# A change to a kernel

A Trainium2 kernel in raw Bass. Each change is traced through the code before it is run; then its result is given, and at the end why.

## The inputs

From the reference program:

~~~python
kernel_name = 'mk_perceiver_d1_seqx_r4_c587e0'
~~~

The reference program's inputs, by name, type and shape:

~~~text
x: float32 [4, 256, 256]
ctx_1024: float32 [4, 4096, 256]
L0_xattn_w_sim: float32 [768]
L0_xattn_b_sim: float32 [1]
L0_xattn_W_qv: float32 [1024, 256]
L0_xattn_b_qv: float32 [256]
L0_attn_Wq: float32 [256, 1024]
L0_attn_Wkv: float32 [256, 2048]
L0_attn_Wo: float32 [1024, 256]
L0_attn_bo: float32 [256]
L0_attn_rel_emb: float32 [32, 16]
L0_ffn_proj_w: float32 [8, 256]
L0_ffn_proj_b: float32 [8]
L0_ffn_expert_bias: float32 [8]
L0_ffn_fc1_w: float32 [8, 512, 256]
L0_ffn_fc1_b: float32 [8, 512]
L0_ffn_fc2_w: float32 [8, 256, 512]
L0_ffn_fc2_b: float32 [8, 256]
L0_ffn_sh1_w: float32 [1024, 256]
L0_ffn_sh1_b: float32 [1024]
L0_ffn_sh2_w: float32 [256, 1024]
L0_ffn_sh2_b: float32 [256]
~~~

## The kernel

This version passes the check below. Parts that the changes do not touch are left out, as marked.

~~~python
from contextlib import ExitStack
import numpy as np
import concourse.bass as bass
from concourse import mybir
F32 = mybir.dt.float32
R32 = mybir.dt.float32r
U32 = mybir.dt.uint32
ALU = mybir.AluOpType
ACT = mybir.ActivationFunctionType
AX = mybir.AxisListType
RMAX = bass.bass_isa.ReduceOp.max
RADD = bass.bass_isa.ReduceOp.add
P = 128
B, N, D = 4, 256, 256
TOK = B * N
TT = TOK // P
IT = N // P
KT = D // P
S_CTX = 4096
SET = 1024
CS = S_CTX // SET
JR = SET // P
HALF = SET // 2
EPS = 1e-5
SLOTS = 2 * IT * CS
H, DH = 16, 64
HD = H * DH
PAIRS = H // 2
BUCKETS, SPAN = 32, 512
E, EH, SH = 8, 512, 1024
CAP = -(-TOK * 2 * 5 // (E * 4))
GW = 2 * N - P
def wait_at(eng, sem, base, per, const, least=0):
    if isinstance(base, int):
        if base * per + const > 0:
            eng.wait_ge(sem, base * per + const)
    else:
        assert least * per + const > 0
        eng.wait_ge(sem, base * per + const)
def carry(eng, passed):
    eng.sem_inc(passed, 1)
class Mem:
    def __init__(self, nc, ctx, stage):
        self.nc, self.ctx, self.stage, self.sems = nc, ctx, stage, []
    def sb(self, name, shape, dt=F32):
        return self.ctx.enter_context(self.nc.sbuf_tensor(f"{self.stage}_{name}", shape, dt))
    def psum(self, name, shape, dt=F32):
        return self.ctx.enter_context(self.nc.psum_tensor(f"{self.stage}_{name}", shape, dt))
    def sem(self, name):
        self.sems.append(self.nc.alloc_semaphore(f"{self.stage}_{name}"))
        return self.sems[-1]
def three_passes(pe, out, lhs, rhs, start, stop):
    pe.matmul(out, lhs[0], rhs[0], start=start, stop=False)
    pe.matmul(out, lhs[0], rhs[1], start=False, stop=False)
    return pe.matmul(out, lhs[1], rhs[0], start=False, stop=stop)
def stage_norm1(nc, g, dram):
    with ExitStack() as ctx:
        m = Mem(nc, ctx, "norm1")
        pT = [m.psum(f"pT{i}", [P, KT, N]) for i in range(B)]
        stats = m.sb("stats", [P, TT, 6])
        mv = m.sb("mv", [P, TT, 2])
# ... lines 62 to 76 stand in the diff
                for i in range(2):
                    sp.dma_start(g.x[:, 4 * i:4 * i + 4, :],
                                 dram["x"].rearrange("b (t p) d -> p (b t) d", p=P)[:, 4 * i:4 * i + 4, :]).then_inc(x_in[i], 16)
                sp.dma_start(g.rawT[0][:, :, :], dram["ctxT"][0]).then_inc(g.T_in[0], 16)
# ... lines 81 to 88 stand in the diff
            @block.gpsimd
            def _(pool):
                pool.memset(g.ident[:, :], 0.0).then_inc(ident_ok, 1)
                pool.memset(neghalf[:, :], -0.5).then_inc(half_ok, 1)
                pool.wait_ge(ident_ok, 1)
                pool.affine_select(out=g.ident[:, :], in_=g.ident[:, :], compare_op=ALU.not_equal, fill=1.0,
                                   base=0, pattern=[[-1, P]], channel_multiplier=1).then_inc(ident_ok, 1)
                pool.wait_ge(half_ok, 1)
                pool.wait_ge(var_ok, 1)
                pool.tensor_tensor(rstd[:, :], var[:, :], neghalf[:, :], ALU.pow).then_inc(rstd_ok, 1)
                for half in range(2):
                    pool.wait_ge(g.cTh_ok, half + 1)
                    cols = slice(half * HALF, (half + 1) * HALF)
                    pool.tensor_tensor(g.cT[0][1][:, :, cols], g.rawT[0][:, :, cols], g.cT[0][0][:, :, cols].bitcast(F32),
                                       ALU.subtract).then_inc(g.cTl_ok, 1)
            @block.vector
            def _(dve):
                for t in range(TT):
                    if t % 4 == 0:
                        dve.wait_ge(x_in[t // 4], 16)
                    dve.bn_stats(stats[:, t, :], g.x[:, t, :]).then_inc(stats_ok, 1)
                for t in range(TT):
                    dve.wait_ge(stats_ok, t + 1)
                    dve.bn_aggr(mv[:, t, :], stats[:, t, :]).then_inc(mv_ok, 1)
                dve.wait_ge(mv_ok, TT)
                dve.tensor_scalar(var[:, :], mv[:, :, 1], EPS, None, ALU.add).then_inc(var_ok, 1)
                dve.wait_ge(rstd_ok, 1)
# ... lines 116 to 127 stand in the diff
                pe.wait_ge(rel_in, 16)
                pe.matmul(pB[0:H, :], rel[:, :], onehot[:, :], start=True, stop=True).then_inc(table_done, 1)
                pe.wait_ge(ident_ok, 2)
                for b in range(B):
                    pe.wait_ge(e_ok, IT * (b + 1))
                    for k in range(KT):
                        for t in range(IT):
                            last = pe.transpose(pT[b][:, k, t * P:(t + 1) * P],
                                                g.e[:, b * IT + t, k * P:(k + 1) * P], g.ident[:, :])
                    last.then_inc(turned, 1)
            @block.scalar
            def _(act):
                act.wait_ge(table_done, 1)
                act.mul(g.table[:, :], pB[0:H, :], DH ** 0.5).then_inc(g.table_ok, 1)
                act.wait_ge(g.T_in[0], 16)
                for half in range(2):
                    cols = slice(half * HALF, (half + 1) * HALF)
                    act.activation(g.cT[0][0][:, :, cols], g.rawT[0][:, :, cols], ACT.Copy).then_inc(g.cTh_ok, 1)
                for b in range(B):
                    act.wait_ge(turned, b + 1)
                    act.activation(g.eT[:, b, :, :], pT[b][:, :, :], ACT.Copy).then_inc(eT_ok, 1)
        g.used.append(m)
def stage_cross(nc, g, dram):
    with ExitStack() as ctx:
        m = Mem(nc, ctx, "cross")
        pS = m.psum("pS", [P, IT, SET])
        pT = [m.psum(f"pT{i}", [P, 4, P]) for i in range(2)]
        pO = [m.psum(f"pO{i}", [P, 512]) for i in range(IT)]
        rawT, rawN, cT = g.rawT, g.rawN, g.cT
        cN = [(m.sb(f"cNh{i}", [P, JR, D], R32), m.sb(f"cNl{i}", [P, JR, D], R32)) for i in range(2)]
        prob = [m.sb(f"prob{i}", [P, IT, SET]) for i in range(2)]
# ... lines 159 to 164 stand in the diff
        part = m.sb("part", [P, IT, CS, D])
        below, w8, wl, wn = (m.sb(n, [P, IT, CS]) for n in ("below", "w8", "wl", "wn"))
# ... lines 167 to 173 stand in the diff
        def passes(slot):
            def run(eng):
                for k in range(PRO):
                    slot(0, k, False)
                with eng.Fori(0, B - 1) as b:
                    for k in range(PRO, PRO + SLOTS):
                        slot(b, k, False)
                for k in range(PRO, PRO + SLOTS):
                    slot(B - 1, k, True)
            return run
        with nc.Block() as block:
            @block.sync
            def _(sp):
                with sp.Fori(0, B * CS // 2 - 1) as pair:
                    for i in range(2):
                        sp.wait_ge(s["cTl_ok"], pair * 4 + 2 * i + 2)
                        carry(sp, g.sp_passed)
                        sp.dma_start(rawT[i][:, :, :], dram["ctxT"][pair * 2 + (i + 2)]).then_inc(T_in[i], 16)
                        sp.wait_ge(s["cNl_ok"], pair * 4 + 2 * i + 2)
                        carry(sp, g.sp_passed)
                        sp.dma_start(rawN[i][:, :, :], dram["ctxN"][pair * 2 + (i + 2)]).then_inc(N_in[i], 16)
                sp.dma_start(g.wqv[:, :, :], dram["wqv"]).then_inc(g.wqv_in, 16)
                sp.wait_ge(g.table_ok, 1)
                sp.dma_start(dram["bias_table"].rearrange("q h (r c) -> (q h) r c", c=SPAN),
                             g.table[:, :].unsqueeze(1).broadcast_to([H, P, SPAN])).then_inc(g.table_out, 16)
                sp.wait_ge(g.table_out, 16)
            @block.tensor
            def _(pe):
                def slot(b, k, last_batch):
                    if k >= 4 and k - 4 < 2 * SLOTS:
                        u = k - 4
                        st, it, half = u // 4, u % 4 // 2, u % 2
                        if not (last_batch and u >= SLOTS):
                            wait_at(pe, s["exp_ok"], b, SLOTS // 2, u // 2 + 1)
                            wait_at(pe, s["ptl_ok"], b, SLOTS, u - 1)
                            for r in range(4):
                                c0 = (half * 4 + r) * P
                                mm = pe.transpose(pT[u % 2][:, r, :], prob[st % 2][:, it, c0:c0 + P], g.ident[:, :])
                            mm.then_inc(s["turned"], 1)
                    if k >= 5 and not (last_batch and k - 5 >= SLOTS):
                        v = k - 5
                        st, it, half = v // 4, v % 4 // 2, v % 2
                        wait_at(pe, s["ptl_ok"], b, SLOTS, v + 1)
                        if it == 0:
                            wait_at(pe, s["cNl_ok"], b, 2 * CS, 2 * st + half + 1)
                        if half == 0:
                            wait_at(pe, s["part_ok"], b, SLOTS // 2, v // 2 - 1)
                        for r in range(4):
                            mm = three_passes(pe, pO[it][:, 0:D], [x[:, r, :] for x in pt[v % 2]],
                                              [x[:, half * 4 + r, :] for x in cN[st % 2]],
                                              half == 0 and r == 0, half == 1 and r == 3)
                        mm.then_inc(s["multiplied"], 1)
                    if not (last_batch and k >= SLOTS):
                        st, it, half = k // 4, k % 4 // 2, k % 2
                        if k % SLOTS == 0:
                            wait_at(pe, s["ql_ok"], b, 1, k // SLOTS + 1)
                        if it == 0:
                            wait_at(pe, s["cTl_ok"], b, 2 * CS, 2 * st + half + 1)
                        if half == 0:
                            wait_at(pe, s["exp_ok"], b, SLOTS // 2, k // 2 - 1)
                        for kt in range(KT):
                            mm = three_passes(pe, pS[:, it, half * HALF:(half + 1) * HALF],
# ... lines 236 to 241 left out
            def _(act):
# ... lines 243 to 259 left out
                def slot(b, k, last_batch):
                    if k == SLOTS and not last_batch:
                        high_of_q(b, 1)
                    if k >= 4 and not (last_batch and k - 4 >= SLOTS):
                        u = k - 4
                        wait_at(act, s["turned"], b, SLOTS, u + 1)
                        wait_at(act, s["multiplied"], b, SLOTS, u - 1)
                        act.activation(pt[u % 2][0][:, :, :], pT[u % 2][:, :, :], ACT.Copy).then_inc(s["pth_ok"], 1)
                    if k >= 2 and k % 2 == 0 and not (last_batch and k - 2 >= SLOTS):
# ... lines 269 to 271 left out
                        wait_at(act, s["turned"], b, SLOTS, max(2 * n - 6, 0))
# ... lines 273 to 310 left out
            def _(dve):
                def make_q(b, nxt):
                    if nxt:
                        wait_at(dve, s["ql_ok"], b, 1, nxt)
                    for kt in range(KT):
                        ins = dve.tensor_scalar(q_raw[:, kt, :], g.eT[:, b + nxt, kt, :], g.wcol[:, kt, 2:3],
                                                g.wcol[:, kt, 1:2], ALU.mult, ALU.add)
                    ins.then_inc(s["q_raw_ok"], 1)
                def low_of_q(b, nxt):
                    wait_at(dve, s["qh_ok"], b, 1, nxt + 1)
                    dve.tensor_tensor(q[1][:, :, :], q_raw[:, :, :], q[0][:, :, :].bitcast(F32),
                                      ALU.subtract).then_inc(s["ql_ok"], 1)
                def join(b, part_no):
                    def link(ins, step):
                        ins.then_inc(s["join"], 1)
                        wait_at(dve, s["join"], b, JOIN, step)
                    cols = bass.ds(b * (IT * CS), IT * CS)
                    if part_no == -2:
                        top = g.rowmax[:, bass.ds(b * IT, IT)]
                        mx = maxes[:, cols].rearrange("p (t c) -> p t c", c=CS)
                        link(dve.tensor_reduce(top, mx, AX.X, ALU.max), 1)
                        dve.tensor_tensor(below[:, :, :], mx, top.unsqueeze(2).broadcast_to([P, IT, CS]),
                                          ALU.subtract).then_inc(s["below_ok"], 1)
                    elif part_no == -1:
                        wait_at(dve, s["w8_ok"], b, 1, 1)
                        link(dve.tensor_tensor(wl[:, :, :], w8[:, :, :],
                                               sums[:, cols].rearrange("p (t c) -> p t c", c=CS), ALU.mult), 2)
                        link(dve.tensor_reduce(total[:, :], wl[:, :, :], AX.X, ALU.add), 3)
                        link(dve.reciprocal(rtotal[:, :], total[:, :]), 4)
                        link(dve.tensor_tensor(wn[:, :, :], w8[:, :, :],
                                               rtotal[:, :].unsqueeze(2).broadcast_to([P, IT, CS]), ALU.mult), 5)
                    else:
                        c = part_no
                        for it in range(IT):
                            acc = g.hq[:, b * IT + it, :]
                            if c == 0:
                                ins = dve.tensor_scalar(acc, part[:, it, c, :], wn[:, it, c:c + 1], None, ALU.mult)
                            else:
                                ins = dve.scalar_tensor_tensor(out=acc, in0=part[:, it, c, :], scalar=wn[:, it, c:c + 1],
                                                               in1=acc, op0=ALU.mult, op1=ALU.add)
                        link(ins, 6 + c)
                JOIN = 5 + CS
                def slot(b, k, last_batch):
                    if k == SLOTS and not last_batch:
                        low_of_q(b, 1)
                    if k == SLOTS - 1 and not last_batch:
                        make_q(b, 1)
                    if k >= 4 and not (last_batch and k - 4 >= SLOTS):
                        u = k - 4
                        wait_at(dve, s["pth_ok"], b, SLOTS, u + 1)
                        dve.tensor_tensor(pt[u % 2][1][:, :, :], pT[u % 2][:, :, :], pt[u % 2][0][:, :, :].bitcast(F32),
                                          ALU.subtract).then_inc(s["ptl_ok"], 1)
                    if k == SLOTS + 7:
                        join(b, -1)
                        join(b, 0)
                    if k > SLOTS + 7:
                        join(b, k - (SLOTS + 7))
                    if k >= 2 and k % 2 == 0 and not (last_batch and k - 2 >= SLOTS):
                        n = (k - 2) // 2
                        st, it = n // 2, n % 2
                        wait_at(dve, s["scored"], b, SLOTS, 2 * n + 2)
                        col = (b + st // CS) * (IT * CS) + (it * CS + st % CS)
                        dve.reduce_max(maxes[:, bass.ds(col, 1)], pS[:, it, :], AX.X).then_inc(s["maxed"], 1)
                        wait_at(dve, s["maxed"], b, SLOTS // 2, n + 1)
                        dve.tensor_scalar(negmax[:, bass.ds(col, 1)], maxes[:, bass.ds(col, 1)], -1.0, None,
                                          ALU.mult).then_inc(s["neg_ok"], 1)
                    if k >= 7 and k % 2 == 1 and not (last_batch and k - 6 >= SLOTS):
                        n = (k - 7) // 2
                        st, it = n // 2 % CS, n % 2
                        wait_at(dve, s["multiplied"], b, SLOTS, 2 * n + 2)
                        dve.tensor_copy(part[:, it, st, :], pO[it][:, 0:D]).then_inc(s["part_ok"], 1)
                    if k == SLOTS + 6:
                        wait_at(dve, s["part_ok"], b, SLOTS // 2, SLOTS // 2 - 1)
# ... lines 384 to 389 stand in the diff
    with ExitStack() as ctx:
        m = Mem(nc, ctx, "mix")
        pX = [m.psum(f"pX{i}", [P, 512]) for i in range(IT)]
        pC = m.psum("pC", [P, 512])
        pN = m.psum("pN", [P, B, KT, N])
        wm = (m.sb("wmh", [P, 2 * KT, D], R32), m.sb("wml", [P, 2 * KT, D], R32))
        w14_raw = m.sb("w14_raw", [P, B, KT, D])
        w14 = (m.sb("w14h", [P, B, KT, D], R32), m.sb("w14l", [P, B, KT, D], R32))
        eTs = (m.sb("eTh", [P, B, KT, N], R32), m.sb("eTl", [P, B, KT, N], R32))
        hqT = (m.sb("hqTh", [P, B, KT, N], R32), m.sb("hqTl", [P, B, KT, N], R32))
        eh_raw = m.sb("eh_raw", [P, B, KT, N])
        eh = (m.sb("ehh", [P, B, KT, N], R32), m.sb("ehl", [P, B, KT, N], R32))
        bq = m.sb("bq", [P, D])
        rm, rmall, below, wx, wxall, wnorm = (m.sb(n, [P, TT]) for n in ("rm", "rmall", "below", "wx", "wxall", "wnorm"))
        bmax, bsum, brec = (m.sb(n, [P, B]) for n in ("bmax", "bsum", "brec"))
        hcT = m.sb("hcT", [P, KT, B])
        stats, mv = m.sb("stats", [P, TT, 6]), m.sb("mv", [P, TT, 2])
        var, rstd, neghalf = m.sb("var", [P, TT]), m.sb("rstd", [P, TT]), m.sb("neghalf", [P, TT])
        n2 = m.sb("n2", [P, TT, D])
        names = ("bq_in", "x_ok", "wmh_ok", "wml_ok", "rm_ok", "rmall_ok", "below_ok", "wx_ok", "wxall_ok", "chain",
                 "wnorm_ok", "hc_done", "hcT_ok", "turned", "hqTh_ok", "hqTl_ok", "eTh_ok", "eTl_ok", "eh_raw_ok",
                 "ehh_ok", "ehl_ok", "w14_raw_ok", "w14h_ok", "w14l_ok", "mixed", "x1_ok", "half_ok", "stats_ok",
                 "mv_ok", "var_ok", "rstd_ok", "n2_ok", "n2_turned", "nTh_ok", "nTl_ok")
        s = {n: m.sem(n) for n in names}
        with nc.Block() as block:
            @block.sync
            def _(sp):
                sp.dma_start(bq[:, :], dram["b_qv"][None, :].broadcast_to([P, D])).then_inc(s["bq_in"], 16)
            @block.gpsimd
            def _(pool):
                pool.wait_ge(s["rm_ok"], 1)
                pool.partition_all_reduce(rmall[:, :], rm[:, :], P, RMAX).then_inc(s["rmall_ok"], 1)
                pool.memset(neghalf[:, :], -0.5).then_inc(s["half_ok"], 1)
                pool.wait_ge(s["wx_ok"], 1)
                pool.partition_all_reduce(wxall[:, :], wx[:, :], P, RADD).then_inc(s["wxall_ok"], 1)
                pool.wait_ge(s["bq_in"], 16)
                pool.tensor_tensor(g.x[:, :, :], g.x[:, :, :], bq[:, :].unsqueeze(1).broadcast_to([P, TT, D]),
                                   ALU.add).then_inc(s["x_ok"], 1)
                for b in range(B):
                    pool.wait_ge(s["eTh_ok"], b + 1)
                    pool.tensor_tensor(eTs[1][:, b, :, :], g.eT[:, b, :, :], eTs[0][:, b, :, :].bitcast(F32),
                                       ALU.subtract).then_inc(s["eTl_ok"], 1)
                pool.wait_ge(s["half_ok"], 1)
                for b in range(B):
                    pool.wait_ge(s["w14h_ok"], b + 1)
                    pool.tensor_tensor(w14[1][:, b, :, :], w14_raw[:, b, :, :], w14[0][:, b, :, :].bitcast(F32),
                                       ALU.subtract).then_inc(s["w14l_ok"], 1)
                for b in range(B):
                    tiles = slice(b * IT, (b + 1) * IT)
                    pool.wait_ge(s["var_ok"], b + 1)
                    pool.tensor_tensor(rstd[:, tiles], var[:, tiles], neghalf[:, tiles], ALU.pow).then_inc(s["rstd_ok"], 1)
            @block.tensor
            def _(pe):
                def turn(src, b, done):
                    for kt in range(KT):
                        for it in range(IT):
                            mm = pe.transpose(pN[:, b, kt, it * P:(it + 1) * P],
                                              src[:, b * IT + it, kt * P:(kt + 1) * P], g.ident[:, :])
                    mm.then_inc(done, 1)
                def mix_hq(b, it):
                    tok = slice(it * P, (it + 1) * P)
                    if it == 0:
                        if b:
# ... lines 453 to 471 left out
                turn(g.hq, 0, s["turned"])
                turn(g.hq, 1, s["turned"])
# ... lines 474 to 481 left out
                turn(g.hq, 2, s["turned"])
                turn(g.hq, 3, s["turned"])
# ... lines 484 to 494 left out
            def _(act):
# ... lines 496 to 499 left out
                for b in range(B):
                    act.activation(eTs[0][:, b, :, :], g.eT[:, b, :, :], ACT.Copy).then_inc(s["eTh_ok"], 1)
                    act.wait_ge(s["turned"], b + 1)
# ... lines 503 to 514 left out
            def _(dve):
# ... lines 516 to 520 left out
                dve.scalar_tensor_tensor(out=rm[:, :], in0=g.rowmax[:, :], scalar=g.bsim[:, 0:1], in1=g.ew1[:, :],
                                         op0=ALU.add, op1=ALU.add).then_inc(s["rm_ok"], 1)
                dve.wait_ge(s["rmall_ok"], 1)
                pairs = lambda a: a[:, :].rearrange("p (b t) -> p b t", t=IT)
                over = lambda a: a[:, :].unsqueeze(2).broadcast_to([P, B, IT])
# ... lines 526 to 528 left out
                link(dve.tensor_reduce(bsum[:, :], pairs(wxall), AX.X, ALU.add))
                link(dve.reciprocal(brec[:, :], bsum[:, :]))
                dve.tensor_tensor(pairs(wnorm), pairs(wx), over(brec), ALU.mult).then_inc(s["wnorm_ok"], 1)
# ... lines 532 to 534 left out
                def hq_parts(b):
# ... lines 536 to 538 left out
                    dve.tensor_tensor(eh_raw[:, b, :, :], pN[:, b, :, :], g.eT[:, b, :, :], ALU.mult).then_inc(s["eh_raw_ok"], 1)
# ... lines 540 to 543 left out
                def weights(b):
                    for kt in range(KT):
                        ins = dve.scalar_tensor_tensor(out=w14_raw[:, b, kt, :], in0=g.wqv[:, 3 * KT + kt, :],
                                                       scalar=hcT[:, kt, b:b + 1], in1=g.wqv[:, kt, :],
                                                       op0=ALU.mult, op1=ALU.add)
                    ins.then_inc(s["w14_raw_ok"], 1)
                def normalise(b):
                    for it in range(IT):
                        dve.wait_ge(s["mixed"], b * IT + it + 1)
                        tile = g.x[:, b * IT + it, :]
                        dve.tensor_tensor(tile, tile, pX[it][:, 0:D], ALU.add).then_inc(s["x1_ok"], 1)
# ... lines 555 to 562 left out
                    dve.tensor_scalar(var[:, b * IT:(b + 1) * IT], mv[:, b * IT:(b + 1) * IT, 1], EPS, None,
                                      ALU.add).then_inc(s["var_ok"], 1)
                    dve.wait_ge(s["rstd_ok"], b + 1)
                    for t in tiles:
                        dve.tensor_scalar(n2[:, t, :], g.x[:, t, :], mv[:, t, 0:1], rstd[:, t:t + 1],
                                          ALU.subtract, ALU.mult).then_inc(s["n2_ok"], 1)
# ... lines 569 to 593 left out
def stage_values(nc, g, dram):
    with ExitStack() as ctx:
# ... lines 596 to 601 left out
        s = {n: m.sem(n) for n in names}
        wv_in = [m.sem(f"wv_in{i}") for i in range(2)]
        with nc.Block() as block:
            @block.sync
            def _(sp):
# ... lines 607 to 609 left out
                sp.dma_start(bo[:, :], dram["bo"][None, :].broadcast_to([P, D])).then_inc(s["bo_in"], 16)
# ... lines 611 to 649 left out
            def _(pool):
                pool.wait_ge(s["bo_in"], 16)
                pool.tensor_tensor(g.x[:, :, :], g.x[:, :, :], bo[:, :].unsqueeze(1).broadcast_to([P, TT, D]),
                                   ALU.add).then_inc(s["bo_ok"], 1)
        g.used.append(m)
def stage_heads(nc, g, dram):
    with ExitStack() as ctx:
# ... lines 657 to 668 left out
        names = ("wqkh_ok", "wqkl_ok", "projected", "qkh_ok", "qkl_ok", "vh_ok", "vl_ok", "scored", "biased", "exp_ok",
                 "recip_ok", "norm_ok", "turned", "pth_ok", "ptl_ok", "multiplied", "oh_ok", "ol_ok")
        s = {n: m.sem(n) for n in names}
        bias_in = [m.sem(f"bias_in{i}") for i in range(2)]
# ... lines 673 to 684 left out
        with nc.Block() as block:
# ... lines 686 to 704 left out
            def _(pe):
# ... lines 706 to 713 left out
                def slot(i, k, last):
# ... lines 715 to 725 left out
                    if k >= 2 and not (last and k - 2 >= UB):
# ... lines 727 to 734 left out
                        mm.then_inc(s["turned"], 1)
# ... lines 736 to 756 left out
            def _(act):
# ... lines 758 to 771 left out
                def slot(i, k, last):
# ... lines 773 to 784 left out
                    if k >= 2 and not (last and k - 2 >= UB):
                        u = k - 2
                        wait_at(act, s["turned"], i, UB, u + 1)
# ... lines 788 to 806 left out
            def _(pool):
# ... lines 808 to 817 left out
                def slot(i, k, last):
                    if k >= 1 and not (last and k - 1 >= UB):
# ... lines 820 to 822 left out
                        for a in range(2 * IT):
                            ins = pool.tensor_scalar(prob[u % 2][:, a, :], prob[u % 2][:, a, :],
                                                     recip[:, u % 2, a:a + 1], 1.0, ALU.mult, ALU.mult)
# ... lines 826 to 835 left out
            def _(dve):
# ... lines 837 to 841 left out
                def slot(i, k, last):
                    if k >= 1 and not (last and (k - 1) // B + 1 >= 2):
                        low_of_qk(i, (k - 1) // B + 1, (k - 1) % B)
                    if not (last and k >= UB):
                        pair, par = k // B, k // B % 2
                        wait_at(dve, s["scored"], i, UB, k + 1)
                        wait_at(dve, s["turned"], i, UB, max(k - 1, 0))
# ... lines 849 to 851 left out
                        for h in range(2):
                            for it in range(IT):
                                a = h * IT + it
                                ins = dve.tensor_tensor_reduce(
                                    prob[k % 2][:, a, :], pS[:, a, :], bias[par][:, h, P - it * P:P - it * P + N],
                                    -DH ** -0.5, 3.0e38, ALU.add, ALU.min, negmax[:, k % 2, a:a + 1])
# ... lines 858 to 879 left out
def stage_out(nc, g, dram):
    with ExitStack() as ctx:
# ... lines 882 to 893 left out
        names = ("zeros_ok", "half_ok", "gate_in", "gateb_in", "gateh_ok", "gatel_ok", "woh_ok", "wol_ok", "mixed",
                 "x_ok", "stats_ok", "mv_ok", "var_ok", "rstd_ok", "n3_ok", "turned", "nTh_ok", "nTl_ok", "gated")
        s = {n: m.sem(n) for n in names}
        wo_in = [m.sem(f"wo_in{i}") for i in range(4)]
        PPP = PAIRS // 4
        with nc.Block() as block:
            @block.sync
            def _(sp):
# ... lines 902 to 905 left out
                sp.dma_start(gate_b[:, :], dram["proj_b"][None, :].broadcast_to([P, E])).then_inc(s["gateb_in"], 16)
                sp.dma_start(g.ebias[:, :], dram["expert_bias"][None, :].broadcast_to([P, E])).then_inc(g.ebias_in, 16)
# ... lines 908 to 911 left out
                sp.dma_start(g.shb2[:, :], dram["sh2_b"][None, :].broadcast_to([P, D])).then_inc(g.shb2_in, 16)
# ... lines 913 to 918 left out
            def _(pool):
# ... lines 920 to 922 left out
                for t in range(TT):
                    pool.wait_ge(s["var_ok"], t + 1)
                    pool.tensor_tensor(rstd[:, t:t + 1], var[:, t:t + 1], neghalf[:, :], ALU.pow).then_inc(s["rstd_ok"], 1)
            @block.tensor
            def _(pe):
                def turn(b):
# ... lines 929 to 935 left out
                    mm.then_inc(s["turned"], 1)
# ... lines 937 to 959 left out
            def _(act):
# ... lines 961 to 966 left out
                for b in range(B):
                    act.wait_ge(s["turned"], b + 1)
                    act.activation(g.nT[0][:, :, b * N:(b + 1) * N], pN[b % 2][:, :, :], ACT.Copy).then_inc(s["nTh_ok"], 1)
            @block.vector
            def _(dve):
# ... lines 972 to 979 left out
                def normalise(t):
                    dve.wait_ge(s["rstd_ok"], t + 1)
                    dve.tensor_scalar(g.n3[:, t, :], g.x[:, t, :], mv[:, t, 0:1], rstd[:, t:t + 1],
                                      ALU.subtract, ALU.mult).then_inc(s["n3_ok"], 1)
# ... lines 984 to 988 left out
                for t in range(TT):
                    dve.wait_ge(s["mixed"], t + 1)
                    dve.tensor_tensor(g.x[:, t, :], g.x[:, t, :], pX[t % 3][:, 0:D], ALU.add).then_inc(s["x_ok"], 1)
# ... lines 992 to 996 left out
                    dve.tensor_scalar(var[:, t:t + 1], mv[:, t, 1:2], EPS, None, ALU.add).then_inc(s["var_ok"], 1)
# ... lines 998 to 1006 left out
                dve.tensor_tensor(g.z[:, :, :], pZ[:, :, :], gate_b[:, :].unsqueeze(1).broadcast_to([P, TT, E]),
                                  ALU.add).then_inc(g.z_ok, 1)
def stage_ffn(nc, g, dram):
    with ExitStack() as ctx:
# ... lines 1011 to 1034 left out
        junk = [m.sb(f"junk{i}", [P, TOK + P]) for i in range(2)]
# ... lines 1036 to 1038 left out
        s = {n: m.sem(n) for n in names}
# ... lines 1040 to 1059 left out
        y = [junk[i][:, 0:RT * D].rearrange("p (r d) -> p r d", r=RT) for i in range(2)]
        back = [g.sh1_raw[:, :, :].rearrange("p a (b d) -> p (a b) d", d=D), g.sh2_raw[:, :, :]]
        names = ("turned", "xTh_ok", "xTl_ok", "w1h_ok", "w1l_ok", "w2h_ok", "w2l_ok", "h_done", "gelu_ok", "hh_ok",
                 "hl_ok", "y_done", "y_ok", "sum_ok", "result_out")
        q = {n: me.sem(n) for n in names}
        b2_in = me.sem("b2_in")
        w1_in, w2_in, rows_in, y_out = ([me.sem(f"{n}{i}") for i in range(2)] for n in ("w1_in", "w2_in", "rows_in", "y_out"))
        back_in = [me.sem(f"back_in{t}") for t in range(TT)]
        LAST = E // 2 - 1
        def at(eng, sem, base, per, const):
            wait_at(eng, sem, base, per, const, least=1)
# ... lines 1071 to 1080 left out
        with nc.Block() as block:
            @block.sync
            def _(sp):
# ... lines 1084 to 1095 left out
                sp.dma_start(b2[:, :, :], dram["fc2_b"][None, :, :].broadcast_to([P, E, D])).then_inc(b2_in, 16)
# ... lines 1097 to 1106 left out
                def one(i, par, left):
                    if left > 1:
# ... lines 1109 to 1114 left out
                        at(sp, q["turned"], i, 2, par + 1)
# ... lines 1116 to 1126 left out
            def _(pool):
# ... lines 1128 to 1141 left out
                pool.tensor_tensor(g.x[:, :, :], g.x[:, :, :], g.shb2[:, :].unsqueeze(1).broadcast_to([P, TT, D]),
                                   ALU.add).then_inc(s["xb_ok"], 1)
# ... lines 1144 to 1182 left out
            def _(pe):
# ... lines 1184 to 1241 left out
                def turn(i, e):
# ... lines 1243 to 1249 left out
                    mm.then_inc(q["turned"], 1)
# ... lines 1251 to 1284 left out
            def _(act):
# ... lines 1286 to 1319 left out
                def high_of_x(i, e):
                    at(act, q["turned"], i, 2, e + 1)
# ... lines 1322 to 1355 left out
            def _(dve):
# ... lines 1357 to 1361 left out
                def wide(a, n):
                    return a.unsqueeze(2).broadcast_to([P, TT, n])
# ... lines 1364 to 1366 left out
                link(dve.tensor_scalar(sig[:, :, :], sig[:, :, :], 1.0, None, ALU.add))
                link(dve.reciprocal(sig[:, :, :], sig[:, :, :]))
                dve.wait_ge(g.ebias_in, 16)
                link(dve.tensor_tensor(sig[:, :, :], sig[:, :, :], g.ebias[:, :].unsqueeze(1).broadcast_to([P, TT, E]), ALU.add))
# ... lines 1371 to 1373 left out
                link(dve.tensor_tensor(pr[:, :, :], sig[:, :, :], wide(col["rmax"][:, :], E), ALU.mult))
                link(dve.tensor_reduce(col["psum_"][:, :], pr[:, :, :], AX.X, ALU.add))
                link(dve.reciprocal(col["rsum"][:, :], col["psum_"][:, :]))
                link(dve.tensor_tensor(pr[:, :, :], pr[:, :, :], wide(col["rsum"][:, :], E), ALU.mult))
# ... lines 1378 to 1384 left out
                link(dve.tensor_tensor(col["two"][:, :], top8[:, :, 0], top8[:, :, 1], ALU.add))
                link(dve.tensor_scalar(col["two"][:, :], col["two"][:, :], 1e-12, None, ALU.max))
                link(dve.reciprocal(col["rtwo"][:, :], col["two"][:, :]))
                link(dve.tensor_tensor(w2[:, :, :], top8[:, :, 0:2], wide(col["rtwo"][:, :], 2), ALU.mult))
                for k in range(2):
                    ins = dve.tensor_tensor(hot[:, :, k, :], iota_f[:, :].unsqueeze(1).broadcast_to([P, TT, E]),
                                            wide(eidx[:, :, k], E), ALU.is_equal)
                link(ins)
                for k in range(2):
                    ins = dve.tensor_tensor(hotw[:, :, k, :], hot[:, :, k, :], wide(w2[:, :, k], E), ALU.mult)
                link(ins)
                link(dve.tensor_tensor(any_[:, :, :], hot[:, :, 0, :], hot[:, :, 1, :], ALU.add))
                link(dve.tensor_tensor(own[:, :, :], hotw[:, :, 0, :], hotw[:, :, 1, :], ALU.add))
                dve.scalar_tensor_tensor(out=own2[:, :, :], in0=any_[:, :, :], scalar=-1.0, in1=own[:, :, :],
                                         op0=ALU.add, op1=ALU.add).then_inc(s["own_ok"], 1)
# ... lines 1400 to 1403 left out
                def rank_pair(u):
# ... lines 1405 to 1409 left out
                    if t:
                        dve.tensor_scalar(junk[k][:, 0:t * P], pR[u % 2][:, 0:t * P], mine, None, ALU.is_ge, ALU.add,
                                          accum_out=counts[:, t, k, 0:1])
                    dve.tensor_scalar(junk[k][:, t * P:TOK], pR[u % 2][:, t * P:TOK], mine, None, ALU.is_gt, ALU.add,
                                      accum_out=counts[:, t, k, 1:2])
                    dve.scalar_tensor_tensor(out=junk[k][:, TOK:TOK + P], in0=pR[u % 2][:, t * P:(t + 1) * P], scalar=mine,
                                             in1=earlier[:, :], op0=ALU.is_equal, op1=ALU.mult,
                                             accum_out=counts[:, t, k, 2:3]).then_inc(s["ranked"], 1)
                def add_shared(t):
                    dve.wait_ge(s["y_done"], t + 1)
                    dve.tensor_tensor(g.x[:, t, :], g.x[:, t, :], pY[t % 2][:, 0:D], ALU.add).then_inc(s["y_ok"], 1)
# ... lines 1421 to 1431 left out
                link(dve.tensor_reduce(rank[:, :, :], counts[:, :, :, :], AX.X, ALU.add))
                link(dve.tensor_scalar(kept[:, :, :], rank[:, :, :], float(CAP), None, ALU.is_lt))
                link(dve.scalar_tensor_tensor(out=place[:, :, :], in0=eidx[:, :, :], scalar=float(TOK), in1=rank[:, :, :],
                                              op0=ALU.mult, op1=ALU.add))
                dve.tensor_copy(g.scatter[:, :, :], place[:, :, :]).then_inc(s["place_ok"], 1)
                link(dve.scalar_tensor_tensor(out=row[:, :, :], in0=eidx[:, :, :], scalar=float(CAP), in1=rank[:, :, :],
                                              op0=ALU.mult, op1=ALU.add))
                link(dve.tensor_tensor(placek[:, :, :], row[:, :, :], kept[:, :, :], ALU.mult))
                dve.tensor_tensor(g.share[:, :, :], w2[:, :, :], kept[:, :, :], ALU.mult).then_inc(g.share_ok, 1)
                dve.tensor_copy(g.gather[:, :, :], placek[:, :, :]).then_inc(g.share_ok, 1)
                for u in range(POOL_H, HALVES * MT):
                    dve.wait_ge(s["hh_ok"], u + 1)
                    dve.tensor_tensor(h[1][:, u % MT, :], h_raw[:, u % 4, :], h[0][:, u % MT, :].bitcast(F32),
                                      ALU.subtract).then_inc(s["hl2_ok"], 1)
                for t in range(4, TT):
                    add_shared(t)
                def low_of_x(i, e):
                    at(dve, q["xTh_ok"], i, 2, e + 1)
                    dve.tensor_tensor(xT[1][:, :, :], pXT[:, :, 0:CAP], xT[0][:, :, :].bitcast(F32),
                                      ALU.subtract).then_inc(q["xTl_ok"], 1)
                def low_of_h(i, e):
                    at(dve, q["hh_ok"], i, 2, e + 1)
                    dve.tensor_tensor(eh[e % 2][1][:, :, :], eh_raw[e % 2][:, :, :], eh[e % 2][0][:, :, :].bitcast(F32),
                                      ALU.subtract).then_inc(q["hl_ok"], 1)
                def rows_out(i, par):
                    dve.wait_ge(b2_in, 16)
                    at(dve, y_out[par], i, 32, 0)
                    for r in range(RT):
                        n = rows_of[r]
                        at(dve, q["y_done"], i, 2 * RT, par * RT + r + 1)
                        dve.tensor_tensor(y[par][0:n, r, :], pY[(par * RT + r) % 2][0:n, 0:D], b2[0:n, bass.ds(i * 2 + par, 1), :].rearrange("p a d -> p (a d)"),
                                          ALU.add).then_inc(q["y_ok"], 1)
                def one(i, par, left):
                    if left > 1:
                        low_of_x(i, par + 2)
                    rows_out(i, par)
                    if left > 0:
                        low_of_h(i, par + 1)
                low_of_x(0, 0)
                low_of_x(0, 1)
                low_of_h(0, 0)
                experts(one)(dve)
                for t in range(TT):
                    dve.wait_ge(back_in[t], 32)
                    for k in range(2):
                        dve.scalar_tensor_tensor(out=g.x[:, t, :], in0=back[k][:, t, :], scalar=g.share[:, t, k:k + 1],
                                                 in1=g.x[:, t, :], op0=ALU.mult, op1=ALU.add).then_inc(q["sum_ok"], 1)
                        dve.wait_ge(q["sum_ok"], 2 * t + k + 1)
class Shared:
    pass
def give_back(nc, g):
    for stage in g.used:
        nc.clear_and_free_semaphores(stage.sems)
    g.used.clear()
    nc.all_engine_barrier()
def program(nc, dram):
    with ExitStack() as ctx:
        g = Shared()
        m = Mem(nc, ctx, "all")
        g.used = []
        g.x = m.sb("x", [P, TT, D])
        g.ident = m.sb("ident", [P, P])
        g.nT = (m.sb("nTh", [P, KT, TOK], R32), m.sb("nTl", [P, KT, TOK], R32))
        g.sp_passed, g.dve_passed, g.pool_passed = (m.sem(n) for n in ("sp_passed", "dve_passed", "pool_passed"))
        g.table_ok, g.table_out = m.sem("table_ok"), m.sem("table_out")
        mid = ExitStack()
        with mid:
            c = Mem(nc, mid, "cr")
            g.e = c.sb("e", [P, TT, D])
            g.eT = c.sb("eT", [P, B, KT, N])
# ... lines 1502 to 1507 stand in the diff
            g.wqv = c.sb("wqv", [P, 4 * KT, D])
            g.wqv_in = c.sem("wqv_in")
            with ExitStack() as sets:
                c = Mem(nc, sets, "sets")
                g.rawT = [c.sb(f"rawT{i}", [P, KT, SET]) for i in range(2)]
                g.rawN = [c.sb(f"rawN{i}", [P, JR, D]) for i in range(2)]
                g.cT = [(c.sb(f"cTh{i}", [P, KT, SET], R32), c.sb(f"cTl{i}", [P, KT, SET], R32)) for i in range(2)]
                g.T_in = [c.sem(f"T_in{i}") for i in range(2)]
                g.N_in = [c.sem(f"N_in{i}") for i in range(2)]
                g.cTh_ok, g.cTl_ok = c.sem("cTh_ok"), c.sem("cTl_ok")
                g.used.append(c)
                stage_norm1(nc, g, dram)
                stage_cross(nc, g, dram)
            stage_mix(nc, g, dram)
            give_back(nc, g)
        with ExitStack() as late:
            c = Mem(nc, late, "at")
            g.oT = (c.sb("oTh", [P, PAIRS, TOK], R32), c.sb("oTl", [P, PAIRS, TOK], R32))
            with ExitStack() as vals:
                c = Mem(nc, vals, "vals")
                g.v = c.sb("v", [P, TT, HD])
                g.wqk_raw = [g.x[:, i * KT:(i + 1) * KT, :] for i in range(2)]
                g.x_kept = c.sem("x_kept")
                g.wqk_in = [c.sem(f"wqk_in{i}") for i in range(2)]
                g.v_ok = [c.sem(f"v_ok{i}") for i in range(2)]
                stage_values(nc, g, dram)
                stage_heads(nc, g, dram)
                give_back(nc, g)
            with ExitStack() as ffn:
                c = Mem(nc, ffn, "ff")
                g.n3 = c.sb("n3", [P, TT, D])
                g.z = c.sb("z", [P, TT, E])
                g.sh1_raw, g.sh2_raw = c.sb("sh1_raw", [P, KT, SH]), c.sb("sh2_raw", [P, SH // P, D])
                g.b1 = c.sb("b1", [P, E * EH // P])
                g.shb1, g.shb2 = c.sb("shb1", [P, SH // P]), c.sb("shb2", [P, D])
                g.ebias = c.sb("ebias", [P, E])
                g.scatter, g.gather = c.sb("scatter", [P, TT, 2], U32), c.sb("gather", [P, TT, 2], U32)
                g.share = c.sb("share", [P, TT, 2])
                g.ebias_in, g.sh1_in, g.sh2_in, g.b1_in, g.shb2_in = (
                    c.sem(n) for n in ("ebias_in", "sh1_in", "sh2_in", "b1_in", "shb2_in"))
                g.places_clear, g.z_ok, g.scattered, g.share_ok = (
                    c.sem(n) for n in ("places_clear", "z_ok", "scattered", "share_ok"))
                stage_out(nc, g, dram)
                stage_ffn(nc, g, dram)
def bucket_table():
    n = -(np.arange(2 * N - 1) - (N - 1))
    exact = BUCKETS // 4
    side = (n < 0) * (BUCKETS // 2)
    n = np.abs(n)
    far = np.log(np.maximum(n, 1).astype(np.float32) / np.float32(exact)) / np.float32(np.log(128 / exact))
    far = exact + (far * np.float32(BUCKETS // 2 - exact)).astype(np.int32)
    bucket = side + np.where(n < exact, n, np.minimum(far, BUCKETS // 2 - 1))
    table = np.zeros((BUCKETS, SPAN), np.float32)
    table[bucket, np.arange(2 * N - 1)] = 1
    return table
def layout(I):
    ctx, wq, wkv = I["ctx_1024"], I["L0_attn_Wq"], I["L0_attn_Wkv"]
    sets = B * CS
    d = {
        "x": I["x"],
        "ctxN": ctx.reshape(sets, P, JR, D),
        "ctxT": ctx.reshape(sets, P, JR, KT, P).transpose(0, 4, 3, 2, 1).reshape(sets, P, KT, SET),
        "wcol": I["L0_xattn_w_sim"].reshape(3, KT, P).transpose(2, 1, 0),
        "w_sim": I["L0_xattn_w_sim"],
        "b_sim": I["L0_xattn_b_sim"],
# ... lines 1573 to 1599 left out
    dram = {k: nc.dram_tensor(k, v.shape, mybir.dt.from_np(v.dtype), kind="ExternalInput").ap() for k, v in arrays.items()}
# ... lines 1601 to 1608 left out
~~~

## The check

Each version is built for the chip and then run in the instruction-level simulator with its race detector on. The run must end, and the outputs must be finite and agree with the reference within bounds. A version can fail by a data race, a semaphore race, a deadlock, NaN or inf, wrong values, a read of memory that it has not written, or a refusal by the build. The simulator fills memory that was never written with NaN and refuses most reads of bytes that still belong to an earlier tile.

## Change 1, to the kernel above

~~~diff
--- before.py
+++ after.py
@@ -62,15 +62,13 @@
         var = m.sb("var", [P, TT])
         rstd = m.sb("rstd", [P, TT])
         neghalf = m.sb("neghalf", [P, TT])
-        w1row = m.sb("w1row", [P, D])
-        junk = m.sb("junk", [P, D])
         pB = m.psum("pB", [P, SPAN])
         onehot, rel = m.sb("onehot", [BUCKETS, SPAN]), m.sb("rel", [BUCKETS, H])
         oh_in, rel_in, table_done = m.sem("oh_in"), m.sem("rel_in"), m.sem("table_done")
         x_in = [m.sem(f"x_in{i}") for i in range(2)]
-        w_in, row_in = m.sem("w_in"), m.sem("row_in")
+        w_in = m.sem("w_in")
         ident_ok, half_ok, stats_ok, mv_ok, var_ok = (m.sem(n) for n in ("ident_ok", "half_ok", "stats_ok", "mv_ok", "var_ok"))
-        rstd_ok, e_ok, turned, eT_ok, ew1_ok = (m.sem(n) for n in ("rstd_ok", "e_ok", "turned", "eT_ok", "ew1_ok"))
+        rstd_ok, e_ok, turned, eT_ok = (m.sem(n) for n in ("rstd_ok", "e_ok", "turned", "eT_ok"))
         with nc.Block() as block:
             @block.sync
             def _(sp):
@@ -81,8 +79,8 @@
                 sp.dma_start(onehot[:, :], dram["onehot"]).then_inc(oh_in, 16)
                 sp.dma_start(rel[:, :], dram["rel_emb"]).then_inc(rel_in, 16)
                 sp.dma_start(g.wcol[:, :, :], dram["wcol"]).then_inc(w_in, 16)
-                sp.dma_start(w1row[:, :], dram["w_sim"][None, 0:D].broadcast_to([P, D])).then_inc(row_in, 16)
-                sp.dma_start(g.bsim[:, :], dram["b_sim"][None, 0:1].broadcast_to([P, 1])).then_inc(row_in, 16)
+                sp.dma_start(g.w1row[:, :], dram["w_sim"][None, 0:D].broadcast_to([P, D])).then_inc(g.row_in, 16)
+                sp.dma_start(g.bsim[:, :], dram["b_sim"][None, 0:1].broadcast_to([P, 1])).then_inc(g.row_in, 16)
                 sp.dma_start(g.rawT[1][:, :, :], dram["ctxT"][1]).then_inc(g.T_in[1], 16)
                 for i in range(2):
                     sp.dma_start(g.rawN[i][:, :, :], dram["ctxN"][i]).then_inc(g.N_in[i], 16)
@@ -116,12 +114,6 @@
                 for t in range(TT):
                     dve.tensor_scalar(g.e[:, t, :], g.x[:, t, :], mv[:, t, 0:1], rstd[:, t:t + 1],
                                       ALU.subtract, ALU.mult).then_inc(e_ok, 1)
-                dve.wait_ge(row_in, 32)
-                dve.wait_ge(e_ok, TT)
-                for t in range(TT):
-                    dve.tensor_tensor_reduce(junk[:, :], g.e[:, t, :], w1row[:, :], 1.0, 0.0, ALU.mult, ALU.add,
-                                             g.ew1[:, t:t + 1]).then_inc(ew1_ok, 1)
-                    dve.wait_ge(ew1_ok, t + 1)
             @block.tensor
             def _(pe):
                 pe.wait_ge(oh_in, 16)
@@ -159,6 +151,7 @@
         pt = [(m.sb(f"pth{i}", [P, 4, P], R32), m.sb(f"ptl{i}", [P, 4, P], R32)) for i in range(2)]
         q_raw = m.sb("q_raw", [P, KT, N])
         q = (m.sb("qh", [P, KT, N], R32), m.sb("ql", [P, KT, N], R32))
+        junk = m.sb("junk", [P, 2, D])
         negmax = m.sb("negmax", [P, B * IT * CS])
         maxes = m.sb("maxes", [P, B * IT * CS])
         sums = m.sb("sums", [P, B * IT * CS])
@@ -167,7 +160,7 @@
         total, rtotal = m.sb("total", [P, IT]), m.sb("rtotal", [P, IT])
         names = ("q_raw_ok", "qh_ok", "ql_ok", "scored", "maxed", "neg_ok", "exp_ok", "turned", "pth_ok", "ptl_ok",
                  "multiplied", "part_ok", "cNh_ok", "cNl_ok", "below_ok", "w8_ok",
-                 "join", "hq_ok")
+                 "join", "ew1_ok")
         s = {n: m.sem(n) for n in names}
         s["cTh_ok"], s["cTl_ok"], T_in, N_in = g.cTh_ok, g.cTl_ok, g.T_in, g.N_in
         PRO = 11
@@ -384,6 +377,12 @@
                         join(b, -2)
                 make_q(0, 0)
                 low_of_q(0, 0)
+                dve.wait_ge(g.row_in, 32)
+                for t in range(TT):
+                    dve.tensor_tensor_reduce(junk[:, t % 2, :], g.e[:, t, :], g.w1row[:, :], 1.0, 0.0, ALU.mult, ALU.add,
+                                             g.ew1[:, t:t + 1]).then_inc(s["ew1_ok"], 1)
+                    if t:
+                        dve.wait_ge(s["ew1_ok"], t)
                 passes(slot)(dve)
         g.used.append(m)
 def stage_mix(nc, g, dram):
@@ -1502,6 +1501,8 @@
             g.hq = c.sb("hq", [P, TT, D])
             g.wcol = c.sb("wcol", [P, KT, 3])
             g.ew1 = c.sb("ew1", [P, TT])
+            g.w1row = c.sb("w1row", [P, D])
+            g.row_in = c.sem("row_in")
             g.bsim = c.sb("bsim", [P, 1])
             g.rowmax = c.sb("rowmax", [P, TT])
             g.table = c.sb("table", [H, SPAN])
~~~

### Trace

1. The diff, hunk by hunk.
- norm1 allocations: `w1row`, the one-row `junk`, and the semaphores `row_in` and `ew1_ok` go. `w_in` stays.
- norm1 sync: the row load goes to `g.w1row`, and it and the `bsim` load increment `g.row_in`.
- norm1 vector: `wait_ge(row_in, 32)`, `wait_ge(e_ok, TT)` and the eight reductions with their waits go.
- cross allocations: `junk` `[P, 2, D]` is added.
- cross names: `hq_ok` is replaced by `ew1_ok`.
- cross vector: after `make_q(0, 0)` and `low_of_q(0, 0)` come a wait on `g.row_in` and eight reductions with a lagging wait.
- program: `g.w1row` and `g.row_in` are added to "cr".

2. Names and lifetimes. `g.w1row` and `g.row_in` are created on `c` before `stage_norm1` is called, and "cr" stays open through mix. The load is issued in norm1 and the row is read in cross, so its storage is not recycled between them. No printed line shows a use of `hq_ok`; part of cross is left out. `row_in` gets 16 + 16, from exactly two loads, and the wait is for 32, which is met only when both are complete. The same tensor and semaphore names appear on both sides. This place closes on `dve.wait_ge(g.row_in, 32)`.

3. Space. Cross holds, per partition in KiB: x 8, ident 0.5, nT 16, e/eT/hq 24, wqv 8, table 2, the sets 64, cN 32, prob 16, pt 8, q_raw and q 6, part 8. That is 192.5, with small columns beside it. The change adds 1 for `w1row` and 2 for `junk`, about 195.5. The Trainium skill's page on SBUF gives about 208 usable, so there is room. PSUM is untouched.

4. The reduction loop. Does `junk` get two unordered writers?
- t=0: writes `junk[:, 0, :]` and `ew1[:, 0:1]`; no wait follows.
- t=1: writes `junk[:, 1, :]` and column 1, then waits for 1, so reduction 0 is complete.
- t=2: writes `junk[:, 0, :]`, whose earlier writer was reduction 0; then waits for 2.
- t=4: writes half 0 after the wait for 3 at t=3, so reductions 0, 1 and 2 are complete, and 2 was the earlier writer of that half.
- t=7: writes half 1 after the wait for 6, which covers reduction 5; then waits for 7.

Increments come from one engine, one queue, in order, so each count names a prefix. Only reduction 7 is outstanding at the end. Nothing else in cross writes `junk`, and each accumulator column is distinct. This closes on `if t: dve.wait_ge(s["ew1_ok"], t)`.

5. Operands. `junk[:, t % 2, :]`, `g.e[:, t, :]` and `g.w1row[:, :]` are each `[P, 256]` in SBUF, F32, starting at partition 0; the accumulator is `[P, 1]`. These are the shapes of the removed instruction, with one more index on `junk`. VectorE may read and write all of them.

6. `g.e` and the removed `wait_ge(e_ok, TT)`. Writers are DVE instructions in norm1. PE still waits for `IT * (b + 1)`, that is 2, 4, 6, 8, before its transposes, so all eight writes are complete before `turned` reaches 4 and ScalarE finishes `eT`. The cross block begins after norm1's block ends; `make_q(0, 0)` already reads `g.eT` across that boundary with no wait of its own, so compute completion is carried across it. The PE wait for 8 also lies before that boundary. No race appears on `g.e`.

7. `g.ew1` in mix. Reduction 7 is not waited for, but mix reads `g.ew1` in the same DVE stream after the whole of cross, whose slots wait on many later DVE increments, and across a block end. The first new slot work touches `pT`, `maxes` and `part`, not `ew1`. The use in `rm` is far behind it and nothing open is left here.

8. The other data the removed waits may have covered. `dve.wait_ge(row_in, 32)` leaves norm1. The loads issued by sync in order are x twice, rawT[0], onehot, rel, `wcol`, the weight row, `bsim`, rawT[1], rawN twice. The norm1 waits that remain are on `x_in`, `g.T_in[0]`, `oh_in` and `rel_in`. Is `g.wcol` waited for?
- Its load is `sp.dma_start(g.wcol[:, :, :], dram["wcol"]).then_inc(w_in, 16)`.
- `w_in` is a local of norm1. All of norm1's engine bodies are readable between the listing and the diff, and none contains a wait on `w_in`. Cross cannot name it.
- Its reader is `make_q`: `g.wcol[:, kt, 2:3]` and `g.wcol[:, kt, 1:2]`, in cross, run first as `make_q(0, 0)`. With `nxt` 0 it has no wait at all.

9. What ordered that read before? The row and `bsim` loads were issued after `wcol` on the same queue. The skill's DMA page states that the semaphore increment is a strongly ordered write, landing only after every earlier write from that SDMA engine. All three have 128 partitions outermost, so k = 16 and they use the same sixteen engines. `row_in` at 32 therefore implied on every engine that `wcol` had landed. The old DVE stream had that wait ahead of `make_q(0, 0)`.

10. Is any order left after the change? The new `dve.wait_ge(g.row_in, 32)` stands after `make_q(0, 0)` and `low_of_q(0, 0)`, so the read comes first. `rel_in`, `oh_in`, `g.T_in[0]` and `x_in` belong to loads issued before `wcol` and say nothing of a later one. `g.T_in[1]` and the `N_in` waits sit in other engines' cross bodies; none is shown ahead of DVE's first instruction. The remaining candidate is the block end. It orders compute, as step 6 needs. For a DMA the skill gives the completion semaphore as the ordering available to a kernel author, and cross itself ends with `sp.wait_ge(g.table_out, 16)`, which suggests that a block end is not relied on to land a DMA. How the builder's block end treats outstanding loads is not printed.

11. Consequence. The load of 128 × 24 bytes probably lands well before cross, so the values read would be right and NaN is unlikely. The write of `wcol` and the read in `make_q(0, 0)` stay unordered by any printed wait, which is what the race detector reports. The later `make_q(b, 1)` reads come after the new wait and are covered.

12. Deadlock. `g.row_in` depends only on sync's norm1 loads. The new reductions only delay DVE's first slot; they need nothing from the other engines' slots.

13. Forecast. The reductions, `junk`, `g.e`, `g.w1row` and space all close. The one fault found is that moving the `row_in` wait behind `make_q(0, 0)` removes the only printed order between the `wcol` load and its first reader. A data race on `wcol` is forecast, with the doubt that the block end may cover outstanding loads.

Verdict before the run: it fails with a data race (chance of passing: 45 in 100).

### Result

The version failed with a data race.

~~~text
RaceCondition: Single-core race (core 0)
READ(cr_wcol) without proper synchronization with prior op WRITE(cr_wcol) that updates norm1_w_in to 16, but this READ only waited on norm1_w_in >= 0. The prior op is SDMA packets on HWDGE queue of SP (qSPDynamicHW) engines 0,1,2,3,4,5,6,7,8,9,10,11,12,13,14,15 (#5 on engine 0).
Prior Instruction I-57 :  SP DMACopy out=[dt.float32@cr_wcol_set:[[6, 128], [1, 6]]] in=[dt.float32@wcol_set:[[6, 128], [1, 6]]] queue=qSPDynamicHW mode=Copy oob_is_err=True cce_op=AluOpType.bypass single_packet=False ant_dge_precooked=True  update:S[norm1_w_in]+=16
Current Instruction I-1593 : DVE TensorScalarPtr out=[dt.float32@cross_q_raw_set:[[512, 128], [1, 256]]] in=[dt.float32@cr_eT_set:[[2048, 128], [1, 256]], dt.float32@cr_wcol_set+2:[[6, 128], [1, 1]], dt.float32@cr_wcol_set+1:[[6, 128], [1, 1]]] op0=AluOpType.mult reverse0=False op1=AluOpType.add reverse1=False apply_transpose=False is_tensor_scalar_addr=False is_scalar_tensor_tensor=False is_tensor_tensor_scan=False negate_second_output=False 
~~~

## Trying a fix

Step 10 of the trace found this fault. `norm1_w_in` is the semaphore of the `g.wcol` load, I-57, and I-1593 is a `tensor_scalar` of `make_q(0, 0)`; "norm1_w_in >= 0" means that VectorE reads `cr_wcol` with nothing waited. A wait for 16 in norm1, where `w_in` is in scope, supplies the order directly.

~~~diff
--- before.py
+++ after.py
@@ -115,4 +115,5 @@
                     dve.tensor_scalar(g.e[:, t, :], g.x[:, t, :], mv[:, t, 0:1], rstd[:, t:t + 1],
                                       ALU.subtract, ALU.mult).then_inc(e_ok, 1)
+                dve.wait_ge(w_in, 16)
             @block.tensor
             def _(pe):
~~~

The load increments `w_in` by 16 once, so 16 means that all of `g.wcol` has landed before VectorE leaves norm1 and reaches any `make_q`. The load waits for nothing from VectorE, so no deadlock arises, and space is unchanged. What may have been hidden is the last reduction: mix reads its `ew1` column although only 7 of its 8 increments were waited for. Block ends and later VectorE waits should cover that, so a pass is likely. Chance of passing: 90 in 100.

The patched version passed the check.

The run confirms that one wait for 16 removes the race and that no second fault was hidden; the patched version was not run on a chip. This cures the fault. "With nothing waited" holds only for `w_in`: VectorE had waited on `x_in` and `rstd_ok`. It takes back nothing of the change. Moving `dve.wait_ge(g.row_in, 32)` ahead of `make_q(0, 0)` would instead restore the order that the version before the change had; that was not run.

## Why change 1 failed

The deciding rule is the DMA page's in the Trainium skill: landed data is shown by the completion semaphore. Before the change, `row_in` at 32 protected the read, since the strongly ordered increments of the later loads on the same engines implied that `wcol` had landed. A chip has no such order in the failing version either and could compute `q_raw` from stale bytes, although the load may land in time; not run.

The trace in hindsight. The forecast was right, and by the reported cause. Steps 8 to 10 decided it, and they hold. The space sum recounts to 192.5 KiB, plus 1 and 2.

Step 10 left open how the block end treats outstanding loads; the message settles that for the checker, which did not count it as a wait for the load. Step 6's assumption that compute completion crosses the block end fits: the reported instruction also reads `cr_eT`, unwaited, yet only `cr_wcol` is named, and the patched version keeps that read and passes. Steps 2 and 10 touched left-out or unshown lines, which did not bear on the verdict.

To carry over. When a change moves or removes a wait on a DMA semaphore, list the earlier loads on the same DMA engines that have a reader with no wait on the load's own semaphore behind it. Check that each such reader still comes after a wait that shows the load has landed, on its own semaphore or on a later one that implies it.
